# A change to a kernel

A Trainium2 kernel in Tile for eight cores. Each change is traced through the code before it is run; then its result is given, and at the end why.

## The inputs

From the reference program:

~~~python
kernel_name = 'mk_sandwich_d2_jaxref_r8_72d48a'
~~~

The reference program's inputs, by name, type and shape, before any split over the cores:

~~~text
L0_attn_x: bfloat16 [8, 512, 128]
L0_attn_ln1_w: bfloat16 [6, 128]
L0_attn_ln1_b: bfloat16 [6, 128]
L0_attn_wq: bfloat16 [6, 128, 128]
L0_attn_wk: bfloat16 [6, 128, 128]
L0_attn_wv: bfloat16 [6, 128, 128]
L0_attn_wo: bfloat16 [6, 128, 128]
L0_attn_bo: bfloat16 [6, 128]
L0_attn_ln2_w: bfloat16 [6, 128]
L0_attn_ln2_b: bfloat16 [6, 128]
L0_attn_w1: bfloat16 [6, 128, 512]
L0_attn_w2: bfloat16 [6, 512, 128]
L0_ffn_W_fc: bfloat16 [512, 128]
L0_ffn_W_proj: bfloat16 [128, 512]
L1_attn_Win: bfloat16 [128, 128]
L1_attn_bin_: bfloat16 [128]
L1_attn_A_log: bfloat16 [128, 64]
L1_attn_B: bfloat16 [128, 64]
L1_attn_C: bfloat16 [128, 64]
L1_attn_Dp: bfloat16 [128]
L1_attn_dt: bfloat16 [128]
L1_attn_Wout: bfloat16 [128, 128]
L1_attn_bout: bfloat16 [128]
L1_ffn_W_r: bfloat16 [128, 128]
L1_ffn_W_k: bfloat16 [128, 128]
L1_ffn_W_v: bfloat16 [128, 128]
L1_ffn_mu_r: bfloat16 [128]
L1_ffn_mu_k: bfloat16 [128]
~~~

## The kernel

This version passes the check below.

~~~python
import math
import numpy as np
import ml_dtypes
import concourse.bass as bass
import concourse.tile as tile
from concourse import mybir
F = mybir.ActivationFunctionType
A = mybir.AluOpType
AX = mybir.AxisListType
BF = mybir.dt.bfloat16
F32 = mybir.dt.float32
F32R = mybir.dt.float32r
DEPTH = 6
NLIM, QLIM = 70.0, 12.0
GROUP = [list(range(8))]
SH = ("core_a", "core_b", "hbm")
def input_shard_spec():
    return {
        "L0_attn_x": (SH, None, None),
        "L1_attn_A_log": (SH, None),
        "L1_attn_B": (SH, None),
        "L1_attn_C": (SH, None),
        "L1_attn_Dp": (SH,),
        "L1_attn_dt": (SH,),
    }
def _spike_thresholds():
    def count(y):
        m, c = 0.0, 0
        for _ in range(5):
            m = 0.9 * m + y - (1.0 if m > 1.0 else 0.0)
            c += m > 1.0
        return c
    th = []
    for k in range(1, 6):
        lo, hi = 0.0, 4.0
        for _ in range(80):
            mid = 0.5 * (lo + hi)
            lo, hi = (lo, mid) if count(mid) >= k else (mid, hi)
        th.append(hi)
    return th
def _consts():
    bf = ml_dtypes.bfloat16
    eye = np.eye(128, dtype=np.float32)
    cen = eye - 1.0 / 128
    blk = np.kron(np.eye(8), np.ones((16, 16))).astype(np.float32)
    small = np.concatenate([eye, cen, blk, 0.5 * cen, np.kron(np.eye(8), np.ones((16, 1)))], axis=1).astype(bf)
    p = np.arange(128)
    f = np.arange(512)
    l = 4 * p[:, None] + np.arange(4)[None, :]
    th = 2 * np.pi * (f + 0.25) / 512
    ang = l[:, :, None] * th[None, None, :]
    fwd = np.stack([np.cos(ang), np.sin(ang)], axis=1).reshape(128, 2 * 4 * 512).astype(bf)
    fp = (np.arange(4)[None, :] * 128 + p[:, None])
    lc = 4 * (np.arange(512) % 128) + np.arange(512) // 128
    ang2 = (2 * np.pi * (fp + 0.25) / 512)[:, :, None] * lc[None, None, :]
    inv = (np.stack([np.cos(ang2), np.sin(ang2)], axis=1) / 512).reshape(128, 2 * 4 * 512).astype(bf)
    return small, fwd, inv
def kernel(tc, ins, outs):
    nc = tc.nc
    small_np, fwd_np, inv_np = _consts()
    small_d = nc.inline_tensor(small_np, name="c_small")
    fwd_d = nc.inline_tensor(fwd_np, name="c_fwd")
    inv_d = nc.inline_tensor(inv_np, name="c_inv")
    TH = _spike_thresholds()
    H2 = range(2)
    with (
        tc.sbuf_pool(name="cst", bufs=1) as cst,
        tc.sbuf_pool(name="wrk", bufs=2) as wrk,
        tc.psum_pool(name="ps", bufs=1) as ps,
        nc.allow_low_precision(reason="bf16 branches"),
        nc.allow_non_contiguous_dma("weights"),
    ):
        V, S, G, T = nc.vector, nc.scalar, nc.gpsimd, nc.tensor
        def mm(out, lhsT, rhs, start=True, stop=True, **k):
            return T.matmul(out, lhsT, rhs, start=start, stop=stop, skip_group_check=True, **k)
        def bank(name, dt=F32, w=512):
            return ps.tile([128, w], dt, name=name, tag="w", bufs=5)
        def bgbank(name, dt=F32, w=512):
            return ps.tile([128, w], dt, name=name, tag="bg", bufs=1)
        def flat(ap):
            return ap.rearrange("p a b -> p (a b)")
        S.preload_act_table_set("natural_log_exp_and_others")
        def D(out, in_):
            nc.sync.dma_start(out=out, in_=in_)
        x0 = cst.tile([128, 4, 128], BF, name="x0")
        D(x0[:], ins["L0_attn_x"][0].rearrange("(p t) c -> p t c", t=4))
        small = cst.tile([128, 520], BF, name="small")
        D(small[:], small_d[:, :])
        I, C, BLK, CH, HB = small[:, 0:128], small[:, 128:256], small[:, 256:384], small[:, 384:512], small[:, 512:520]
        rowsA = cst.tile([12, 128], BF, name="rowsA")
        rowsB = cst.tile([22, 128], BF, name="rowsB")
        wqkv = cst.tile([128, 6, 3, 128], BF, name="wqkv")
        wo2 = cst.tile([128, 6, 5, 128], BF, name="wo2")
        w1 = cst.tile([128, 6, 512], BF, name="w1")
        L = lambda n: ins["L0_attn_" + n]
        D(rowsA[0:6, :], L("ln1_w")[:, :])
        for j, n in enumerate(("wq", "wk", "wv")):
            D(wqkv[:, 0, j, :], L(n)[0])
        D(rowsA[6:12, :], L("ln1_b")[:, :])
        D(rowsB[0:6, :], L("ln2_w")[:, :])
        D(rowsB[6:12, :], L("ln2_b")[:, :])
        D(rowsB[12:18, :], L("bo")[:, :])
        D(wo2[:, 0, 0, :], L("wo")[0])
        D(w1[:, 0, :], L("w1")[0])
        D(wo2[:, 0, 1:5, :], L("w2")[0].rearrange("(b f) c -> f b c", b=4))
        for k, n in enumerate(("L1_attn_bout", "L1_ffn_mu_r", "L1_ffn_mu_k", "L1_attn_bin_")):
            D(rowsB[18 + k:19 + k, :], ins[n][:].unsqueeze(0))
        for j, n in enumerate(("wq", "wk", "wv")):
            D(wqkv[:, 1:6, j, :], L(n)[1:6].rearrange("i p c -> p i c"))
        D(wo2[:, 1:6, 0, :], L("wo")[1:6].rearrange("i p c -> p i c"))
        D(w1[:, 1:6, :], L("w1")[1:6].rearrange("i p c -> p i c"))
        for i in range(1, DEPTH):
            D(wo2[:, i, 1:5, :], L("w2")[i].rearrange("(b f) c -> f b c", b=4))
        binr = cst.tile([1, 128], BF, name="binr")
        D(binr[:], ins["L1_attn_bin_"][:].unsqueeze(0))
        dpr = cst.tile([1, 16], BF, name="dpr")
        D(dpr[:], ins["L1_attn_Dp"][:].unsqueeze(0))
        ssm = cst.tile([8, 3, 2, 64], BF, name="ssm")
        for k, n in enumerate(("A_log", "B", "C")):
            D(ssm[:, k], ins["L1_attn_" + n].rearrange("(h d) n -> d h n", h=2))
        dtt = cst.tile([8, 2], BF, name="dtt")
        D(dtt[:], ins["L1_attn_dt"][:].rearrange("(h d) -> d h", h=2))
        fcw = cst.tile([128, 4, 128], BF, name="fcw")
        D(fcw[:], ins["L0_ffn_W_fc"].rearrange("(b f) c -> f b c", b=4))
        pjw = cst.tile([128, 512], BF, name="pjw")
        D(pjw[:], ins["L0_ffn_W_proj"][:, :])
        sq5 = cst.tile([128, 5, 128], BF, name="sq5")
        for k, n in enumerate(("L1_attn_Win", "L1_attn_Wout", "L1_ffn_W_r", "L1_ffn_W_k", "L1_ffn_W_v")):
            D(sq5[:, k], ins[n][:, :])
        fwd = cst.tile([128, 2, 4, 512], BF, name="fwd")
        D(fwd[:].rearrange("p a b c -> p (a b c)"), fwd_d[:, :])
        inv = cst.tile([128, 2, 4, 512], BF, name="inv")
        D(inv[:].rearrange("p a b c -> p (a b c)"), inv_d[:, :])
        def const(name, v, dt=F32, w=1):
            t = cst.tile([128, w], dt, name=name)
            V.memset(t[:], v)
            return t
        eps = const("eps", 1e-5)
        eps25 = const("eps25", 25e-5)
        eps4 = const("eps4", 4e-5)
        oc = const("oc", 1.0 / 128, BF)
        o1 = const("o1", 1.0, BF, 128)
        nth = cst.tile([128, 5], F32, name="nth")
        for k in range(5):
            V.memset(nth[:, k:k + 1], -float(TH[k]))
        bs = cst.tile([128, 4, 6], F32, name="bs")
        mv = cst.tile([128, 4, 2], F32, name="mv")
        lv0 = cst.tile([128, 4], F32, name="lv0")
        rs0 = cst.tile([128, 4], F32, name="rs0")
        h0 = cst.tile([128, 4, 128], F32R, name="h0")
        for h in H2:
            sl = slice(2 * h, 2 * h + 2)
            for t in (2 * h, 2 * h + 1):
                V.bn_stats(bs[:, t, :], x0[:, t, :])
            for t in (2 * h, 2 * h + 1):
                V.bn_aggr(mv[:, t, :], bs[:, t, :])
            S.activation(lv0[:, sl], mv[:, sl, 1], F.Ln, bias=eps[:, 0:1])
            S.activation(rs0[:, sl], lv0[:, sl], F.Exp, scale=-0.5)
        Ir = cst.tile([128, 128], F32R, name="Ir")
        V.tensor_copy(Ir[:], I)
        for t in range(4):
            V.tensor_scalar(h0[:, t, :], x0[:, t, :], mv[:, t, 0:1], rs0[:, t:t + 1], op0=A.subtract, op1=A.mult)
        Z = [ps.tile([128, 512], F32, name=f"Z{h}", tag="Z", bufs=2) for h in H2]
        def enter():
            for h in H2:
                for t in range(2):
                    mm(Z[h][:, t * 128:t * 128 + 128], h0[:, 2 * h + t, :], Ir[:], start=t == 0)
        enter()
        ZA = [z[:, 0:256] for z in Z]
        def columns(rows, n, name):
            p = bgbank(name + "_p", BF, 1024)
            T.transpose(p[:, 0:n], rows[:], I[0:n, 0:n])
            v = cst.tile([128, n], F32, name=name)
            V.tensor_copy(v[:], p[:, 0:n])
            b = cst.tile([128, n], BF, name=name + "b")
            V.tensor_copy(b[:], p[:, 0:n])
            return v, b
        vA, vAb = columns(rowsA, 12, "vA")
        def ln(h, src, cb=None, out=None, fine=False, e=eps):
            cp = wrk.tile([128, 256], F32 if fine else BF, name="cp", tag=f"cp{h}{fine}")
            sq = wrk.tile([128, 256], BF, name="sq", tag=f"sq{h}")
            def copy():
                if cb is None:
                    V.tensor_copy(cp[:], src)
                else:
                    V.tensor_scalar(cp[:], src, cb, None, op0=A.add)
            if True:
                S.activation(sq[:], src, F.Square, bias=0.0 if cb is None else cb)
                copy()
            else:
                copy()
                V.tensor_tensor(sq[:], cp[:], cp[:], op=A.mult)
            r = bank("lnr")
            for t in range(2):
                mm(r[:, 256 + t:257 + t], sq[:, t * 128:t * 128 + 128], oc[:])
            spare = bank("spare")
            for _ in range(6):
                mm(spare[:, 0:128], I, sq[:, 0:128])
            lv = wrk.tile([128, 2], F32, name="lv", tag=f"lv{h}")
            S.activation(lv[:], r[:, 256:258], F.Ln, bias=e[:, 0:1])
            rs = wrk.tile([128, 2], F32R if fine else BF, name="rs", tag=f"rs{h}{fine}")
            S.activation(rs[:], lv[:], F.Exp, scale=-0.5)
            for t in range(2):
                mm(r[:, t * 128:t * 128 + 128], rs[:, t:t + 1].to_broadcast([128, 128]), Ir[:] if fine else I)
            if out is None:
                out = wrk.tile([128, 256], F32R if fine else BF, name="xn", tag=f"xn{h}{fine}")[:]
            a, b = cp[:], r[:, 0:256]
            if len(out.shape) == 3:
                a, b = (v.rearrange("p (a b) -> p a b", a=2) for v in (a, b))
            V.tensor_tensor(out, a, b, op=A.mult)
            return out
        If = cst.tile([128, 128], F32, name="If")
        G.tensor_copy(If[:], I)
        bqs = cst.tile([128, 6, 4], F32, name="bqs")
        def prep_a(i):
            wf = cst.tile([128, 3, 128], BF, name=f"wf{i}")
            E = V if i == 0 else G
            E.tensor_scalar(flat(wf[:]), flat(wqkv[:, i]), vA[:, i:i + 1], 1.0, op0=A.mult, op1=A.mult)
            pb = bgbank("pq")
            mm(pb[:, 0:1], wqkv[:, i, 0, :], vAb[:, 6 + i:7 + i])
            mm(pb[:, 1:2], wqkv[:, i, 2, :], vAb[:, 6 + i:7 + i])
            sqw = wrk.tile([128, 256], BF, name="sqw")
            G.tensor_tensor(sqw[:], flat(wf[:])[:, 0:256], flat(wf[:])[:, 0:256], op=A.mult)
            bq = bqs[:, i, :]
            V.tensor_copy(bq[:, 0:2], pb[:, 0:2])
            return dict(wf=wf, bq=bq, sqw=sqw)
        def prep_b(i, d, cb):
            E = V if i == 0 else G
            l2w, l2b, bo = vBs[0][:, i:i + 1], vBs[1][:, 6 + i:7 + i], vBs[1][:, 12 + i:13 + i]
            woc = cst.tile([128, 5, 128], BF, name=f"woc{i}")
            smm = wrk.tile([128, 5], F32, name="smm")
            if i == 0:
                sm = wrk.tile([128, 5], F32, name="sm")
                V.tensor_reduce(sm[:], wo2[:, i], axis=AX.X, op=A.add)
                V.tensor_scalar(smm[:], sm[:], 1.0 / 128, None, op0=A.mult)
                V.tensor_tensor(woc[:], wo2[:, i], smm[:].unsqueeze(2).to_broadcast([128, 5, 128]), op=A.subtract)
            else:
                tr = wrk.tile([128, 5, 128], F32, name="tr")
                src, k, at = wo2[:, i], 64, 0
                while k >= 1:
                    dst = tr[:, :, at:at + k]
                    G.tensor_tensor(dst, src[:, :, 0:k], src[:, :, k:2 * k], op=A.add)
                    src, at, k = dst, at + k, k // 2
                G.tensor_scalar(smm[:].unsqueeze(2), src, 1.0 / 128, 1.0, op0=A.mult, op1=A.mult)
                G.tensor_tensor(woc[:], wo2[:, i], smm[:].unsqueeze(2).to_broadcast([128, 5, 128]), op=A.subtract)
            w1f = cst.tile([128, 512], BF, name=f"w1f{i}")
            E.tensor_scalar(w1f[:], w1[:, i], l2w, 0.99, op0=A.mult, op1=A.mult)
            pb = bgbank("pb")
            for k in range(2):
                mm(pb[:, 10 + k:11 + k], d["sqw"][:, k * 128:k * 128 + 128], o1[:, 0:1])
            V.tensor_copy(d["bq"][:, 2:4], pb[:, 10:12])
            for b in range(4):
                mm(pb[:, b:b + 1], w1[:, i, b * 128:b * 128 + 128], l2b)
            b1 = cst.tile([128, 4], F32, name=f"b1{i}")
            V.tensor_scalar(b1[:], pb[:, 0:4], 0.99, None, op0=A.mult)
            bb = wrk.tile([128, 5], BF, name="bb")
            V.tensor_copy(bb[:, 0:4], pb[:, 0:4])
            V.tensor_copy(bb[:, 4:5], d["bq"][:, 1:2])
            mm(pb[:, 8:9], woc[:, 0, :], bb[:, 4:5], stop=False)
            mm(pb[:, 8:9], C, bo, start=False)
            for b in range(4):
                mm(pb[:, 9:10], woc[:, 1 + b, :], bb[:, b:b + 1], start=b == 0, stop=b == 3)
            cbs = cst.tile([128, 2], F32, name=f"cbs{i}")
            if cb is None:
                V.tensor_copy(cbs[:, 0:1], pb[:, 8:9])
            else:
                V.tensor_tensor(cbs[:, 0:1], pb[:, 8:9], cb, op=A.add)
            V.scalar_tensor_tensor(cbs[:, 1:2], pb[:, 9:10], 0.01, cbs[:, 0:1], op0=A.mult, op1=A.add)
            pt = bgbank("pt", BF, 1024)
            for b in range(4):
                T.transpose(pt[:, b * 128:b * 128 + 128], w1[:, i, b * 128:b * 128 + 128], I)
            w1t = wrk.tile([128, 512], BF, name="w1t")
            S.activation(w1t[:], pt[:, 0:512], F.Copy)
            pl = bgbank("pl")
            for b in range(4):
                mm(pl[:, 0:128], w1t[:, b * 128:b * 128 + 128], woc[:, 1 + b, :], start=b == 0, stop=b == 3)
            lin = cst.tile([128, 128], BF, name=f"lin{i}")
            V.tensor_scalar(lin[:], pl[:, 0:128], l2w, 0.01, op0=A.mult, op1=A.mult)
            d.update(w1f=w1f, woc=woc, b1=b1, lin=lin, ca=cbs[:, 0:1], cf=cbs[:, 1:2])
        P = [prep_a(0)]
        vs = [cst.tile([128, 2, 128], BF, name=f"vs{h}") for h in H2]
        vBs = []
        def layer(i, safe=False, between=None):
            d = P[i]
            wf = d["wf"]
            cb = P[i - 1]["cf"] if i else None
            kq, vp, ek, eq = [], [], [], []
            xs = [ln(h, ZA[h], cb) for h in H2]
            if safe:
                km = wrk.tile([128, 3], F32, name="km")
                for h in H2:
                    kT = bank("kT")
                    mm(kT[:, 0:256], wf[:, 1, :], xs[h])
                    V.tensor_reduce(km[:, h:h + 1], kT[:, 0:256], axis=AX.X, op=A.max, negate=True)
                V.tensor_tensor(km[:, 2:3], km[:, 0:1], km[:, 1:2], op=A.min)
                dk = wrk.tile([128, 128], BF, name="dk")
                V.tensor_scalar(dk[:], I, km[:, 2:3], None, op0=A.mult)
                dq = wrk.tile([128, 128], BF, name="dq")
                V.tensor_scalar(dq[:], I, d["bq"][:, 0:1], None, op0=A.mult)
            for h in H2:
                x = xs[h]
                q, v = bank("kq"), bank("vp")
                kq.append(q), vp.append(v)
                e1 = wrk.tile([128, 256], BF, name="eq", tag=f"eq{h}")
                e2 = wrk.tile([128, 256], BF, name="ek", tag=f"ek{h}")
                eq.append(e1), ek.append(e2)
                def qside():
                    mm(q[:, 256:512], wf[:, 0, :], x, start=h == 0)
                    if safe:
                        qt = bank("qt")
                        for t in range(2):
                            mm(qt[:, t * 128:t * 128 + 128], x[:, t * 128:t * 128 + 128], wf[:, 0, :], start=t == 0)
                            mm(qt[:, t * 128:t * 128 + 128], o1[:], dq[:], start=False)
                        nm = wrk.tile([128, 16], F32, name="nm")
                        V.tensor_reduce(nm[:], qt[:, 0:256].rearrange("p (a b) -> p a b", b=16), axis=AX.X, op=A.max, negate=True)
                        nme = wrk.tile([128, 16, 16], BF, name="nme")
                        V.tensor_copy(nme[:], nm[:].unsqueeze(2).to_broadcast([128, 16, 16]))
                        for t in range(2):
                            mm(q[:, 256 + t * 128:384 + t * 128], flat(nme[:, 8 * t:8 * t + 8, :]), I, start=False)
                    return lambda: S.activation(e1[:], q[:, 256:512], F.Exp, bias=d["bq"][:, 0:1])
                def kside():
                    for t in range(2):
                        mm(q[:, t * 128:t * 128 + 128], x[:, t * 128:t * 128 + 128], wf[:, 1, :], start=h == 1 and t == 0)
                        if safe:
                            mm(q[:, t * 128:t * 128 + 128], o1[:], dk[:], start=False)
                    return lambda: S.activation(e2[:], q[:, 0:256], F.Exp)
                order = (qside, kside) if h == 0 else (kside, qside)
                acts = [f() for f in order]
                for a in acts:
                    a()
                for t in range(2):
                    mm(v[:, t * 128:t * 128 + 128], x[:, t * 128:t * 128 + 128], wf[:, 2, :], start=t == 0)
                V.tensor_copy(flat(vs[h][:]), v[:, 0:256])
            if between is not None:
                between()
            cx = bank("cx")
            for h in H2:
                for t in range(2):
                    mm(cx[:, 0:128], vs[h][:, t, :], ek[h][:, t * 128:t * 128 + 128], start=h == 0 and t == 0)
            for h in H2:
                for t in range(2):
                    mm(cx[:, 128:129], ek[h][:, t * 128:t * 128 + 128], o1[:, 0:1], start=False)
            cm = wrk.tile([128, 128], BF, name="cm")
            V.tensor_tensor(cm[:], cx[:, 0:128], BLK, op=A.mult)
            rk = wrk.tile([128, 1], F32, name="rk")
            V.reciprocal(rk[:], cx[:, 128:129])
            mm(cx[:, 256:384], cm[:], d["woc"][:, 0, :], start=False)
            M = wrk.tile([128, 128], BF, name="M")
            V.tensor_scalar(M[:], cx[:, 256:384], rk[:, 0:1], 1.0, op0=A.mult, op1=A.mult)
            for h in H2:
                for t in range(2):
                    mm(vp[h][:, 256 + 8 * t:264 + 8 * t], eq[h][:, t * 128:t * 128 + 128], HB, start=t == 0)
                r_ = wrk.tile([128, 16], F32, name="rq", tag=f"rq{h}")
                V.reciprocal(r_[:], vp[h][:, 256:272])
                x_ = wrk.tile([128, 16, 16], BF, name="rse", tag=f"rse{h}")
                V.tensor_copy(x_[:], r_[:].unsqueeze(2).to_broadcast([128, 16, 16]))
                for t in range(2):
                    mm(vp[h][:, t * 128:t * 128 + 128], flat(x_[:, 8 * t:8 * t + 8, :]), I, start=False)
                n_ = wrk.tile([128, 256], BF, name="qn", tag=f"qn{h}")
                V.tensor_tensor(n_[:], eq[h][:], vp[h][:, 0:256], op=A.mult)
                mm(ZA[h], M[:], n_[:], start=False)
            xs = [ln(h, ZA[h], d["ca"]) for h in H2]
            for h in H2:
                x = xs[h]
                hss = []
                for b in range(4):
                    hp = bank("hp")
                    mm(hp[:, 0:256], d["w1f"][:, b * 128:b * 128 + 128], x)
                    hs = wrk.tile([128, 256], BF, name="hs", tag=f"hs{h}", bufs=4)
                    if b == 1 or (b == 3 and h == 0):
                        V.tensor_scalar(hs[:], hp[:, 0:256], d["b1"][:, b:b + 1], 0.0, op0=A.add, op1=A.max)
                    else:
                        S.activation(hs[:], hp[:, 0:256], F.Relu, bias=d["b1"][:, b:b + 1])
                    hss.append(hs)
                mm(ZA[h], d["lin"][:], x, start=False)
                for b in range(4):
                    mm(ZA[h], d["woc"][:, 1 + b, :], hss[b][:], start=False)
        def first():
            vBs.extend(columns(rowsB, 22, "vB"))
            prep_b(0, P[0], None)
        for i in range(DEPTH):
            layer(i, between=first if i == 0 else None)
            if i + 1 < DEPTH:
                P.append(prep_a(i + 1))
                prep_b(i + 1, P[i + 1], P[i]["cf"])
        g4 = cst.tile([128, 4], F32, name="g4")
        gb = cst.tile([128, 6], F32, name="gb")
        G.tensor_tensor(gb[:], bqs[:, :, 0], bqs[:, :, 0], op=A.mult)
        V.tensor_reduce(g4[:, 0:1], gb[:], axis=AX.X, op=A.max)
        V.tensor_reduce(g4[:, 1:2], bqs[:, :, 2:4], axis=AX.XY, op=A.max)
        V.tensor_scalar(g4[:, 2:3], g4[:, 0:1], 1.0 / QLIM**2, None, op0=A.mult)
        V.scalar_tensor_tensor(g4[:, 3:4], g4[:, 1:2], 128.0 / NLIM**2, g4[:, 2:3], op0=A.mult, op1=A.max)
        gp = bgbank("gp")
        T.transpose(gp[0:1, 0:128], g4[:, 3:4], If[:])
        g1 = cst.tile([1, 2], F32, name="g1")
        V.tensor_reduce(g1[:, 0:1], gp[0:1, 0:128], axis=AX.X, op=A.max)
        gi = cst.tile([1, 1], mybir.dt.int32, name="gi")
        V.tensor_scalar(gi[:], g1[:, 0:1], 1.0, None, op0=A.is_gt)
        def transposed(src, n, name, dt=BF):
            p = bgbank(name + "_p", BF, 1024)
            for k in range(n):
                T.transpose(p[:, k * 128:k * 128 + 128], src(k), I)
            o = cst.tile([128, n * 128], dt, name=name)
            S.activation(o[:], p[:, 0:n * 128], F.Copy)
            return o
        fcT = transposed(lambda k: fcw[:, k, :], 4, "fcT", F32R)
        pjT = transposed(lambda k: pjw[:, k * 128:k * 128 + 128], 4, "pjT", F32R)
        s4 = transposed(lambda k: sq5[:, (0, 2, 3, 4)[k], :], 4, "s4")
        winT, wrT, wkT, wvT = (s4[:, k * 128:k * 128 + 128] for k in range(4))
        po = bgbank("po")
        mm(po[:, 0:128], sq5[:, 1, :], C)
        mm(po[:, 128:129], C, vBs[1][:, 18:19], start=False)
        mm(po[:, 256:384], o1[0:1, :], binr[:], start=False)
        woutT = cst.tile([128, 128], BF, name="woutT")
        V.tensor_copy(woutT[:], po[:, 0:128])
        boutc = cst.tile([128, 1], F32, name="boutc")
        V.tensor_copy(boutc[:], po[:, 128:129])
        binb = cst.tile([128, 128], BF, name="binb")
        V.tensor_copy(binb[:], po[:, 256:384])
        mixes = []
        for k, wt in ((19, wrT), (20, wkT)):
            a = cst.tile([128, 128], BF, name=f"mixa{k}")
            V.tensor_scalar(a[:], wt, vBs[0][:, k:k + 1], None, op0=A.mult)
            om = cst.tile([128, 1], F32, name=f"om{k}")
            V.tensor_scalar(om[:], vBs[0][:, k:k + 1], -1.0, 1.0, op0=A.mult, op1=A.add)
            b = cst.tile([128, 128], BF, name=f"mixb{k}")
            V.tensor_scalar(b[:], wt, om[:, 0:1], None, op0=A.mult)
            mixes.append((a, b))
        a1 = cst.tile([8, 2, 64], F32, name="a1")
        S.activation(a1[:], ssm[:, 0], F.Exp, scale=-1.0)
        dtb = dtt[:].unsqueeze(2).to_broadcast([8, 2, 64])
        ld = cst.tile([8, 2, 2, 64], F32, name="ld")
        V.tensor_tensor(ld[:, 0], a1[:], dtb, op=A.mult)
        cb = cst.tile([8, 2, 64], F32, name="cb")
        V.tensor_tensor(cb[:], ssm[:, 1], ssm[:, 2], op=A.mult)
        V.tensor_tensor(ld[:, 1], cb[:], dtb, op=A.mult)
        lt_p = bgbank("lt_p")
        for k in range(2):
            T.transpose(lt_p[:, 8 * k:8 * k + 8], ld[:, k].rearrange("d h n -> d (h n)"), If[0:8, 0:8])
        lt = cst.tile([128, 16], F32, name="lt")
        V.tensor_copy(lt[:], lt_p[:, 0:16])
        io = cst.tile([128, 128], F32, name="io")
        G.iota(io[:], [[4, 128]], base=0, channel_multiplier=0, allow_small_or_imprecise_dtypes=True)
        pw = cst.tile([128, 8, 128], F32, name="pw")
        G.tensor_tensor(pw[:], lt[:, 0:8].unsqueeze(2).to_broadcast([128, 8, 128]), io[:].unsqueeze(1).to_broadcast([128, 8, 128]), op=A.mult)
        pwe = cst.tile([128, 8, 128], F32R, name="pwe")
        for k in range(4):
            S.activation(pwe[:, 2 * k:2 * k + 2], pw[:, 2 * k:2 * k + 2], F.Exp, scale=-1.0)
        wq4 = cst.tile([128, 8, 2, 4], F32R, name="wq4")
        V.tensor_scalar(wq4[:].rearrange("p a b c -> p (a b c)"), io[:, 0:64], 0.0, None, op0=A.mult)
        eq4 = cst.tile([128, 4, 8], F32, name="eq4")
        for q in range(4):
            S.activation(eq4[:, q, :], lt[:, 0:8], F.Exp, scale=-float(q))
        for hh in range(2):
            sl = slice(64 * hh, 64 * hh + 64)
            for q in range(4):
                V.tensor_tensor(wq4[sl, :, hh, q], eq4[sl, q, :], lt[sl, 8:16], op=A.mult)
        kk_p = bgbank("kk_p")
        for dd in range(8):
            mm(kk_p[:, dd * 8:dd * 8 + 8], pwe[:, dd, :], wq4[:, dd].rearrange("p a b -> p (a b)"))
        kk = cst.tile([128, 4, 16], BF, name="kk")
        V.tensor_copy(kk[:].rearrange("p q (h d) -> p d h q", h=2), kk_p[:, 0:64].rearrange("p (d h q) -> p d h q", h=2, q=4))
        kf_p = bgbank("kf_p")
        for cs in range(2):
            for fb in range(4):
                sl = slice((cs * 4 + fb) * 16, (cs * 4 + fb) * 16 + 16)
                for q in range(4):
                    mm(kf_p[:, sl], fwd[:, cs, q, fb * 128:fb * 128 + 128], kk[:, q, :], start=q == 0, stop=q == 3 and cs == 1)
                if cs == 0:
                    mm(kf_p[:, sl], o1[0:1, :], dpr[:], start=False)
        kmine = cst.tile([128, 128], BF, name="kmine")
        V.tensor_copy(kmine[:], kf_p[:, 0:128])
        kall = cst.tile([128, 8, 128], BF, name="kall")
        with tc.collective(replica_groups=GROUP, shared_outs=[kall[:]], sems=1) as cc:
            (rk_,) = cc.sems
            n_ = cc.remote_dma_broadcast_einops(kall[:], kmine[:], remote_sem=rk_, repeat="R p f -> S p R f")
            cc.wait_inc(rk_, n_, acquire=[kall[:]])
        kv = kall[:].rearrange("p r (s d) -> p s r d", s=8)
        KRR = cst.tile([128, 4, 2, 128], BF, name="KRR")
        KII = cst.tile([128, 4, 2, 128], BF, name="KII")
        for cs in H2:
            G.tensor_copy(KRR[:, :, cs, :].rearrange("p s (r d) -> p s r d", r=8), kv[:, 0:4])
            G.tensor_copy(KII[:, :, cs, :].rearrange("p s (r d) -> p s r d", r=8), kv[:, 4:8])
        xt_p = bgbank("xt_p", BF, 1024)
        for t in range(4):
            T.transpose(xt_p[:, t * 128:t * 128 + 128], x0[:, t, :], I)
        x0T = cst.tile([128, 512], BF, name="x0T")
        V.tensor_copy(x0T[:], xt_p[:, 0:512])
        unsafe = nc.values_load(gi[0:1, 0:1], min_val=0, max_val=1)
        with tc.If(unsafe > 0):
            enter()
            for i in range(DEPTH):
                layer(i, safe=True)
        def keep(k, h, dt=F32R):
            return cst.tile([128, 256], dt, name=f"t{k}_{h}")[:]
        t1, t2, t3, XA = [], [], [], []
        for h in H2:
            t1.append(ln(h, ZA[h], P[5]["cf"], keep(1, h), fine=True))
            x = ps.tile([128, 512], F32, name=f"X{h}", tag="Z", bufs=2)
            mm(x[:, 0:256], C, x0T[:, h * 256:h * 256 + 256], stop=False)
            mm(x[:, 0:256], Ir[:], t1[h], start=False)
            XA.append(x[:, 0:256])
        h2s = [[], []]
        zs = [ln(h, XA[h], fine=True) for h in H2]
        for h in H2:
            z = zs[h]
            for b in range(4):
                hp = bank("hp2")
                mm(hp[:, 0:256], fcT[:, b * 128:b * 128 + 128], z)
                h2 = wrk.tile([128, 256], F32R, name="h2", tag=f"h2{h}", bufs=4)
                hr = wrk.tile([128, 256], F32, name="hr", tag=f"hr{h}")
                S.activation(hr[:], hp[:, 0:256], F.Relu)
                (G if b == 1 else V).tensor_tensor(h2[:], hr[:], hr[:], op=A.mult)
                h2s[h].append(h2)
        yp = [bank("yp") for h in H2]
        cn = [bank("cnt") for h in H2]
        for h in H2:
            for b in range(4):
                mm(yp[h][:, 0:256], pjT[:, b * 128:b * 128 + 128], h2s[h][b][:], start=b == 0, stop=b == 3)
        for k in range(5):
            for h in H2:
                sk = wrk.tile([128, 256], BF, name="sk", tag=f"sk{h}", bufs=3)
                if h == 0:
                    V.tensor_scalar(sk[:], yp[h][:, 0:256], float(TH[k]), None, op0=A.is_gt)
                else:
                    S.activation(sk[:], yp[h][:, 0:256], F.Sign, bias=nth[:, k:k + 1])
                mm(cn[h][:, 0:256], (C, CH)[h], sk[:], start=k == 0, stop=k == 4)
        for h in H2:
            t2.append(ln(h, cn[h][:, 0:256], None, keep(2, h), e=eps25))
            mm(XA[h], Ir[:], t2[h], start=False)
        u = wrk.tile([128, 4, 128], BF, name="u")
        zs = [ln(h, XA[h]) for h in H2]
        for h in H2:
            z = zs[h]
            up = bank("up")
            for t in range(2):
                mm(up[:, t * 128:t * 128 + 128], z[:, t * 128:t * 128 + 128], winT, start=t == 0)
            V.tensor_tensor(u[:, 2 * h:2 * h + 2], up[:, 0:256].rearrange("p (a b) -> p a b", a=2), binb[:].unsqueeze(1).to_broadcast([128, 2, 128]), op=A.add)
        ufs = [bank("uf") for g in H2]
        for g in H2:
            for fb in range(2):
                for cs in range(2):
                    at = (2 * fb + cs) * 128
                    for t in range(4):
                        f0 = (2 * g + fb) * 128
                        mm(ufs[g][:, at:at + 128], fwd[:, cs, t, f0:f0 + 128], u[:, t, :], start=t == 0 and fb == 0 and cs == 0)
        yts = [bank("yt") for h in H2]
        for g in H2:
            p = ufs[g]
            us = wrk.tile([128, 2, 2, 128], BF, name="us")
            S.activation(us[:].rearrange("p a b c -> p (a b c)"), p[:], F.Copy)
            pa = wrk.tile([128, 2, 2, 128], BF, name="pa")
            pb = wrk.tile([128, 2, 2, 128], BF, name="pb")
            V.tensor_tensor(pa[:], us[:], KRR[:, 2 * g:2 * g + 2], op=A.mult)
            V.tensor_tensor(pb[:], us[:], KII[:, 2 * g:2 * g + 2], op=A.mult)
            yr = wrk.tile([128, 2, 128], BF, name="yr")
            yi = wrk.tile([128, 2, 128], BF, name="yi")
            V.tensor_tensor(yr[:], pa[:, :, 0], pb[:, :, 1], op=A.subtract)
            V.tensor_tensor(yi[:], pa[:, :, 1], pb[:, :, 0], op=A.add)
            for cs, y in ((0, yr), (1, yi)):
                for h in H2:
                    for fb in range(2):
                        mm(yts[h][:, 0:256], y[:, fb, :], inv[:, cs, 2 * g + fb, h * 256:h * 256 + 256], start=g == 0 and cs == 0 and fb == 0)
        for h in H2:
            ys = wrk.tile([128, 256], BF, name="ys", tag=f"ys{h}")
            S.activation(ys[:], yts[h][:, 0:256], F.Copy)
            op_ = bank("op")
            mm(op_[:, 0:256], woutT[:], ys[:])
            t3.append(ln(h, op_[:, 0:256], boutc[:, 0:1], keep(3, h)))
            mm(XA[h], Ir[:], t3[h], start=False)
        z3 = wrk.tile([128, 4, 130], BF, name="z3")
        V.memset(z3[:, 3, 0:2], 0.0)
        for h in H2:
            ln(h, XA[h], None, z3[:, 2 * h:2 * h + 2, 2:130])
        cur = lambda s: z3[:, s, 2:130]
        prv = lambda s: z3[:, s - 1, 2:130] if s else z3[:, 3, 1:129]
        (ra, rb), (ka, kb) = mixes
        mine = [cst.tile([128, 256], BF, name=f"mine{h}") for h in H2]
        bsb, rps, ovs, st = [None, None], [None, None], [None, None], [None, None]
        for h in (1, 0):
            fo = bgbank("fo")
            for t in range(2):
                dst = fo[:, t * 128:t * 128 + 128]
                mm(dst, I, x0[:, 2 * h + t, :], start=t == 0)
                for tk in (t1, t2, t3):
                    mm(dst, tk[h][:, t * 128:t * 128 + 128], Ir[:], start=False)
            b_ = wrk.tile([128, 256], F32, name="bsb", tag=f"bsb{h}")
            S.activation(b_[:], fo[:, 0:256], F.Copy)
            bsb[h] = b_
        for h in (1, 0):
            rp, kp = bank("rp"), bank("kp")
            rps[h] = rp
            for t in range(2):
                s_ = 2 * h + t
                dst = kp[:, t * 128:t * 128 + 128]
                mm(dst, ka[:], cur(s_), start=t == 0)
                mm(dst, kb[:], prv(s_), start=False)
            for t in range(2):
                s_ = 2 * h + t
                dst = rp[:, t * 128:t * 128 + 128]
                mm(dst, cur(s_), ra[:], start=t == 0)
                mm(dst, prv(s_), rb[:], start=False)
            k2 = wrk.tile([128, 256], BF, name="k2", tag=f"k2{h}")
            kr = wrk.tile([128, 256], BF, name="kr", tag=f"kr{h}")
            S.activation(kr[:], kp[:, 0:256], F.Relu)
            V.tensor_tensor(k2[:], kr[:], kr[:], op=A.mult)
            rg = wrk.tile([128, 256], F32, name="rg", tag=f"rg{h}")
            S.activation(rg[:], rp[:, 0:256], F.Tanh, scale=0.5)
            vv = bank("vv")
            for t in range(2):
                mm(vv[:, t * 128:t * 128 + 128], k2[:, t * 128:t * 128 + 128], wvT, start=t == 0)
            ov = wrk.tile([128, 2, 128], F32, name="ov", tag=f"ov{h}")
            V.scalar_tensor_tensor(flat(ov[:]), rg[:], 1.0, vv[:, 0:256], op0=A.add, op1=A.mult)
            ovs[h] = ov
        S.preload_act_table_set("natural_log_exp_and_others")
        for h in (1, 0):
            ov = ovs[h]
            b6 = wrk.tile([128, 2, 6], F32, name="b6", tag=f"b6{h}")
            m2 = wrk.tile([128, 2, 2], F32, name="m2", tag=f"m2{h}")
            for t in range(2):
                V.bn_stats(b6[:, t, :], ov[:, t, :])
            for t in range(2):
                V.bn_aggr(m2[:, t, :], b6[:, t, :])
            l_ = wrk.tile([128, 2], F32, name="l4", tag=f"l4{h}")
            S.activation(l_[:], m2[:, :, 1], F.Ln, bias=eps4[:, 0:1])
            r_ = wrk.tile([128, 2], F32, name="r4", tag=f"r4{h}")
            S.activation(r_[:], l_[:], F.Exp, scale=-0.5)
            t4 = cst.tile([128, 2, 128], F32, name=f"t4_{h}")
            for t in range(2):
                V.tensor_scalar(t4[:, t, :], ov[:, t, :], m2[:, t, 0:1], r_[:, t:t + 1], op0=A.subtract, op1=A.mult)
            V.tensor_tensor(mine[h][:], flat(t4[:]), bsb[h][:], op=A.add)
        every = [cst.tile([128, 8, 256], BF, name=f"every{h}") for h in H2]
        with tc.collective(replica_groups=GROUP, shared_outs=[every[1][:], every[0][:]], sems=2) as cc:
            n_ = [cc.remote_dma_broadcast_einops(every[h][:], mine[h][:], remote_sem=cc.sems[h], repeat="R p f -> S p R f") for h in (1, 0)]
            for h in (1, 0):
                cc.wait_inc(cc.sems[h], n_[1 - h], acquire=[every[h][:]])
        for h in (1, 0):
            nc.sync.dma_start(out=outs[0].rearrange("b (p t) c -> p b t c", t=4)[:, :, 2 * h:2 * h + 2, :], in_=every[h][:].rearrange("p r (t c) -> p r t c", t=2))
~~~

## The check

Each version is built for the chip and then run in the instruction-level simulator with its race detector on. The run must end, and the outputs must be finite and agree with the reference within bounds. A version can fail by a data race, a semaphore race, a deadlock, NaN or inf, wrong values, a read of memory that it has not written, or a refusal by the build. The simulator fills memory that was never written with NaN and refuses most reads of bytes that still belong to an earlier tile. Tile gives a tile its slot at its first write; tiles of one tag take their slots in the order in which the code first writes them, while other ready work may be reordered; a deadlock over slots is found when the kernel is built. The race detector takes semaphore waits and drains, with what follows from them, as order. Queue order serves between TensorE's matmuls and transposes, except in the row-tile case below; on another engine it does not order a compute instruction's write after an earlier compute instruction's read, whatever the distance. It also counts as data races, when nothing orders them, two engines on one PSUM bank and 32-partition quadrant, reads included; two matmuls from different row tiles of one tiling mode into one bank and quadrant; and two Pool instructions in which different Q7 cores both read or both write the same 16 partitions, the cores being counted from each operand's start partition. A wait on an engine's compute instruction covers its earlier compute instructions. Most reads of SBUF or PSUM bytes last written under another tensor's name are refused, padding included.

## Change 1, to the kernel above

~~~diff
--- before.py
+++ after.py
@@ -486,149 +486,154 @@
             T.transpose(xt_p[:, t * 128:t * 128 + 128], x0[:, t, :], I)
         x0T = cst.tile([128, 512], BF, name="x0T")
         V.tensor_copy(x0T[:], xt_p[:, 0:512])
+        kept = {(k, h): cst.tile([128, 256], F32R, name=f"t{k}_{h}") for k in (1, 2, 3) for h in H2}
+        mine = [cst.tile([128, 256], BF, name=f"mine{h}") for h in H2]
+        def keep(k, h):
+            return kept[k, h][:]
+        def rest():
+            t1, t2, t3, XA = [], [], [], []
+            for h in H2:
+                t1.append(ln(h, ZA[h], P[5]["cf"], keep(1, h), fine=True))
+                x = ps.tile([128, 512], F32, name=f"X{h}", tag="Z", bufs=2)
+                mm(x[:, 0:256], C, x0T[:, h * 256:h * 256 + 256], stop=False)
+                mm(x[:, 0:256], Ir[:], t1[h], start=False)
+                XA.append(x[:, 0:256])
+            h2s = [[], []]
+            zs = [ln(h, XA[h], fine=True) for h in H2]
+            for h in H2:
+                z = zs[h]
+                for b in range(4):
+                    hp = bank("hp2")
+                    mm(hp[:, 0:256], fcT[:, b * 128:b * 128 + 128], z)
+                    h2 = wrk.tile([128, 256], F32R, name="h2", tag=f"h2{h}", bufs=4)
+                    hr = wrk.tile([128, 256], F32, name="hr", tag=f"hr{h}")
+                    S.activation(hr[:], hp[:, 0:256], F.Relu)
+                    (G if b == 1 else V).tensor_tensor(h2[:], hr[:], hr[:], op=A.mult)
+                    h2s[h].append(h2)
+            yp = [bank("yp") for h in H2]
+            cn = [bank("cnt") for h in H2]
+            for h in H2:
+                for b in range(4):
+                    mm(yp[h][:, 0:256], pjT[:, b * 128:b * 128 + 128], h2s[h][b][:], start=b == 0, stop=b == 3)
+            for k in range(5):
+                for h in H2:
+                    sk = wrk.tile([128, 256], BF, name="sk", tag=f"sk{h}", bufs=3)
+                    if h == 0:
+                        V.tensor_scalar(sk[:], yp[h][:, 0:256], float(TH[k]), None, op0=A.is_gt)
+                    else:
+                        S.activation(sk[:], yp[h][:, 0:256], F.Sign, bias=nth[:, k:k + 1])
+                    mm(cn[h][:, 0:256], (C, CH)[h], sk[:], start=k == 0, stop=k == 4)
+            for h in H2:
+                t2.append(ln(h, cn[h][:, 0:256], None, keep(2, h), e=eps25))
+                mm(XA[h], Ir[:], t2[h], start=False)
+            u = wrk.tile([128, 4, 128], BF, name="u")
+            zs = [ln(h, XA[h]) for h in H2]
+            for h in H2:
+                z = zs[h]
+                up = bank("up")
+                for t in range(2):
+                    mm(up[:, t * 128:t * 128 + 128], z[:, t * 128:t * 128 + 128], winT, start=t == 0)
+                V.tensor_tensor(u[:, 2 * h:2 * h + 2], up[:, 0:256].rearrange("p (a b) -> p a b", a=2), binb[:].unsqueeze(1).to_broadcast([128, 2, 128]), op=A.add)
+            ufs = [bank("uf") for g in H2]
+            for g in H2:
+                for fb in range(2):
+                    for cs in range(2):
+                        at = (2 * fb + cs) * 128
+                        for t in range(4):
+                            f0 = (2 * g + fb) * 128
+                            mm(ufs[g][:, at:at + 128], fwd[:, cs, t, f0:f0 + 128], u[:, t, :], start=t == 0 and fb == 0 and cs == 0)
+            yts = [bank("yt") for h in H2]
+            for g in H2:
+                p = ufs[g]
+                us = wrk.tile([128, 2, 2, 128], BF, name="us")
+                S.activation(us[:].rearrange("p a b c -> p (a b c)"), p[:], F.Copy)
+                pa = wrk.tile([128, 2, 2, 128], BF, name="pa")
+                pb = wrk.tile([128, 2, 2, 128], BF, name="pb")
+                V.tensor_tensor(pa[:], us[:], KRR[:, 2 * g:2 * g + 2], op=A.mult)
+                V.tensor_tensor(pb[:], us[:], KII[:, 2 * g:2 * g + 2], op=A.mult)
+                yr = wrk.tile([128, 2, 128], BF, name="yr")
+                yi = wrk.tile([128, 2, 128], BF, name="yi")
+                V.tensor_tensor(yr[:], pa[:, :, 0], pb[:, :, 1], op=A.subtract)
+                V.tensor_tensor(yi[:], pa[:, :, 1], pb[:, :, 0], op=A.add)
+                for cs, y in ((0, yr), (1, yi)):
+                    for h in H2:
+                        for fb in range(2):
+                            mm(yts[h][:, 0:256], y[:, fb, :], inv[:, cs, 2 * g + fb, h * 256:h * 256 + 256], start=g == 0 and cs == 0 and fb == 0)
+            for h in H2:
+                ys = wrk.tile([128, 256], BF, name="ys", tag=f"ys{h}")
+                S.activation(ys[:], yts[h][:, 0:256], F.Copy)
+                op_ = bank("op")
+                mm(op_[:, 0:256], woutT[:], ys[:])
+                t3.append(ln(h, op_[:, 0:256], boutc[:, 0:1], keep(3, h)))
+                mm(XA[h], Ir[:], t3[h], start=False)
+            z3 = wrk.tile([128, 4, 130], BF, name="z3")
+            V.memset(z3[:, 3, 0:2], 0.0)
+            for h in H2:
+                ln(h, XA[h], None, z3[:, 2 * h:2 * h + 2, 2:130])
+            cur = lambda s: z3[:, s, 2:130]
+            prv = lambda s: z3[:, s - 1, 2:130] if s else z3[:, 3, 1:129]
+            (ra, rb), (ka, kb) = mixes
+            bsb, rps, ovs, st = [None, None], [None, None], [None, None], [None, None]
+            for h in (1, 0):
+                fo = bgbank("fo")
+                for t in range(2):
+                    dst = fo[:, t * 128:t * 128 + 128]
+                    mm(dst, I, x0[:, 2 * h + t, :], start=t == 0)
+                    for tk in (t1, t2, t3):
+                        mm(dst, tk[h][:, t * 128:t * 128 + 128], Ir[:], start=False)
+                b_ = wrk.tile([128, 256], F32, name="bsb", tag=f"bsb{h}")
+                S.activation(b_[:], fo[:, 0:256], F.Copy)
+                bsb[h] = b_
+            for h in (1, 0):
+                rp, kp = bank("rp"), bank("kp")
+                rps[h] = rp
+                for t in range(2):
+                    s_ = 2 * h + t
+                    dst = kp[:, t * 128:t * 128 + 128]
+                    mm(dst, ka[:], cur(s_), start=t == 0)
+                    mm(dst, kb[:], prv(s_), start=False)
+                for t in range(2):
+                    s_ = 2 * h + t
+                    dst = rp[:, t * 128:t * 128 + 128]
+                    mm(dst, cur(s_), ra[:], start=t == 0)
+                    mm(dst, prv(s_), rb[:], start=False)
+                k2 = wrk.tile([128, 256], BF, name="k2", tag=f"k2{h}")
+                kr = wrk.tile([128, 256], BF, name="kr", tag=f"kr{h}")
+                S.activation(kr[:], kp[:, 0:256], F.Relu)
+                V.tensor_tensor(k2[:], kr[:], kr[:], op=A.mult)
+                rg = wrk.tile([128, 256], F32, name="rg", tag=f"rg{h}")
+                S.activation(rg[:], rp[:, 0:256], F.Tanh, scale=0.5)
+                vv = bank("vv")
+                for t in range(2):
+                    mm(vv[:, t * 128:t * 128 + 128], k2[:, t * 128:t * 128 + 128], wvT, start=t == 0)
+                ov = wrk.tile([128, 2, 128], F32, name="ov", tag=f"ov{h}")
+                V.scalar_tensor_tensor(flat(ov[:]), rg[:], 1.0, vv[:, 0:256], op0=A.add, op1=A.mult)
+                ovs[h] = ov
+            S.preload_act_table_set("natural_log_exp_and_others")
+            for h in (1, 0):
+                ov = ovs[h]
+                b6 = wrk.tile([128, 2, 6], F32, name="b6", tag=f"b6{h}")
+                m2 = wrk.tile([128, 2, 2], F32, name="m2", tag=f"m2{h}")
+                for t in range(2):
+                    V.bn_stats(b6[:, t, :], ov[:, t, :])
+                for t in range(2):
+                    V.bn_aggr(m2[:, t, :], b6[:, t, :])
+                l_ = wrk.tile([128, 2], F32, name="l4", tag=f"l4{h}")
+                S.activation(l_[:], m2[:, :, 1], F.Ln, bias=eps4[:, 0:1])
+                r_ = wrk.tile([128, 2], F32, name="r4", tag=f"r4{h}")
+                S.activation(r_[:], l_[:], F.Exp, scale=-0.5)
+                t4 = wrk.tile([128, 2, 128], F32, name="t4", tag=f"t4{h}")
+                for t in range(2):
+                    V.tensor_scalar(t4[:, t, :], ov[:, t, :], m2[:, t, 0:1], r_[:, t:t + 1], op0=A.subtract, op1=A.mult)
+                V.tensor_tensor(mine[h][:], flat(t4[:]), bsb[h][:], op=A.add)
         unsafe = nc.values_load(gi[0:1, 0:1], min_val=0, max_val=1)
-        with tc.If(unsafe > 0):
+        with tc.If(unsafe < 1) as cmp:
+            rest()
+        with cmp.Else():
             enter()
             for i in range(DEPTH):
                 layer(i, safe=True)
-        def keep(k, h, dt=F32R):
-            return cst.tile([128, 256], dt, name=f"t{k}_{h}")[:]
-        t1, t2, t3, XA = [], [], [], []
-        for h in H2:
-            t1.append(ln(h, ZA[h], P[5]["cf"], keep(1, h), fine=True))
-            x = ps.tile([128, 512], F32, name=f"X{h}", tag="Z", bufs=2)
-            mm(x[:, 0:256], C, x0T[:, h * 256:h * 256 + 256], stop=False)
-            mm(x[:, 0:256], Ir[:], t1[h], start=False)
-            XA.append(x[:, 0:256])
-        h2s = [[], []]
-        zs = [ln(h, XA[h], fine=True) for h in H2]
-        for h in H2:
-            z = zs[h]
-            for b in range(4):
-                hp = bank("hp2")
-                mm(hp[:, 0:256], fcT[:, b * 128:b * 128 + 128], z)
-                h2 = wrk.tile([128, 256], F32R, name="h2", tag=f"h2{h}", bufs=4)
-                hr = wrk.tile([128, 256], F32, name="hr", tag=f"hr{h}")
-                S.activation(hr[:], hp[:, 0:256], F.Relu)
-                (G if b == 1 else V).tensor_tensor(h2[:], hr[:], hr[:], op=A.mult)
-                h2s[h].append(h2)
-        yp = [bank("yp") for h in H2]
-        cn = [bank("cnt") for h in H2]
-        for h in H2:
-            for b in range(4):
-                mm(yp[h][:, 0:256], pjT[:, b * 128:b * 128 + 128], h2s[h][b][:], start=b == 0, stop=b == 3)
-        for k in range(5):
-            for h in H2:
-                sk = wrk.tile([128, 256], BF, name="sk", tag=f"sk{h}", bufs=3)
-                if h == 0:
-                    V.tensor_scalar(sk[:], yp[h][:, 0:256], float(TH[k]), None, op0=A.is_gt)
-                else:
-                    S.activation(sk[:], yp[h][:, 0:256], F.Sign, bias=nth[:, k:k + 1])
-                mm(cn[h][:, 0:256], (C, CH)[h], sk[:], start=k == 0, stop=k == 4)
-        for h in H2:
-            t2.append(ln(h, cn[h][:, 0:256], None, keep(2, h), e=eps25))
-            mm(XA[h], Ir[:], t2[h], start=False)
-        u = wrk.tile([128, 4, 128], BF, name="u")
-        zs = [ln(h, XA[h]) for h in H2]
-        for h in H2:
-            z = zs[h]
-            up = bank("up")
-            for t in range(2):
-                mm(up[:, t * 128:t * 128 + 128], z[:, t * 128:t * 128 + 128], winT, start=t == 0)
-            V.tensor_tensor(u[:, 2 * h:2 * h + 2], up[:, 0:256].rearrange("p (a b) -> p a b", a=2), binb[:].unsqueeze(1).to_broadcast([128, 2, 128]), op=A.add)
-        ufs = [bank("uf") for g in H2]
-        for g in H2:
-            for fb in range(2):
-                for cs in range(2):
-                    at = (2 * fb + cs) * 128
-                    for t in range(4):
-                        f0 = (2 * g + fb) * 128
-                        mm(ufs[g][:, at:at + 128], fwd[:, cs, t, f0:f0 + 128], u[:, t, :], start=t == 0 and fb == 0 and cs == 0)
-        yts = [bank("yt") for h in H2]
-        for g in H2:
-            p = ufs[g]
-            us = wrk.tile([128, 2, 2, 128], BF, name="us")
-            S.activation(us[:].rearrange("p a b c -> p (a b c)"), p[:], F.Copy)
-            pa = wrk.tile([128, 2, 2, 128], BF, name="pa")
-            pb = wrk.tile([128, 2, 2, 128], BF, name="pb")
-            V.tensor_tensor(pa[:], us[:], KRR[:, 2 * g:2 * g + 2], op=A.mult)
-            V.tensor_tensor(pb[:], us[:], KII[:, 2 * g:2 * g + 2], op=A.mult)
-            yr = wrk.tile([128, 2, 128], BF, name="yr")
-            yi = wrk.tile([128, 2, 128], BF, name="yi")
-            V.tensor_tensor(yr[:], pa[:, :, 0], pb[:, :, 1], op=A.subtract)
-            V.tensor_tensor(yi[:], pa[:, :, 1], pb[:, :, 0], op=A.add)
-            for cs, y in ((0, yr), (1, yi)):
-                for h in H2:
-                    for fb in range(2):
-                        mm(yts[h][:, 0:256], y[:, fb, :], inv[:, cs, 2 * g + fb, h * 256:h * 256 + 256], start=g == 0 and cs == 0 and fb == 0)
-        for h in H2:
-            ys = wrk.tile([128, 256], BF, name="ys", tag=f"ys{h}")
-            S.activation(ys[:], yts[h][:, 0:256], F.Copy)
-            op_ = bank("op")
-            mm(op_[:, 0:256], woutT[:], ys[:])
-            t3.append(ln(h, op_[:, 0:256], boutc[:, 0:1], keep(3, h)))
-            mm(XA[h], Ir[:], t3[h], start=False)
-        z3 = wrk.tile([128, 4, 130], BF, name="z3")
-        V.memset(z3[:, 3, 0:2], 0.0)
-        for h in H2:
-            ln(h, XA[h], None, z3[:, 2 * h:2 * h + 2, 2:130])
-        cur = lambda s: z3[:, s, 2:130]
-        prv = lambda s: z3[:, s - 1, 2:130] if s else z3[:, 3, 1:129]
-        (ra, rb), (ka, kb) = mixes
-        mine = [cst.tile([128, 256], BF, name=f"mine{h}") for h in H2]
-        bsb, rps, ovs, st = [None, None], [None, None], [None, None], [None, None]
-        for h in (1, 0):
-            fo = bgbank("fo")
-            for t in range(2):
-                dst = fo[:, t * 128:t * 128 + 128]
-                mm(dst, I, x0[:, 2 * h + t, :], start=t == 0)
-                for tk in (t1, t2, t3):
-                    mm(dst, tk[h][:, t * 128:t * 128 + 128], Ir[:], start=False)
-            b_ = wrk.tile([128, 256], F32, name="bsb", tag=f"bsb{h}")
-            S.activation(b_[:], fo[:, 0:256], F.Copy)
-            bsb[h] = b_
-        for h in (1, 0):
-            rp, kp = bank("rp"), bank("kp")
-            rps[h] = rp
-            for t in range(2):
-                s_ = 2 * h + t
-                dst = kp[:, t * 128:t * 128 + 128]
-                mm(dst, ka[:], cur(s_), start=t == 0)
-                mm(dst, kb[:], prv(s_), start=False)
-            for t in range(2):
-                s_ = 2 * h + t
-                dst = rp[:, t * 128:t * 128 + 128]
-                mm(dst, cur(s_), ra[:], start=t == 0)
-                mm(dst, prv(s_), rb[:], start=False)
-            k2 = wrk.tile([128, 256], BF, name="k2", tag=f"k2{h}")
-            kr = wrk.tile([128, 256], BF, name="kr", tag=f"kr{h}")
-            S.activation(kr[:], kp[:, 0:256], F.Relu)
-            V.tensor_tensor(k2[:], kr[:], kr[:], op=A.mult)
-            rg = wrk.tile([128, 256], F32, name="rg", tag=f"rg{h}")
-            S.activation(rg[:], rp[:, 0:256], F.Tanh, scale=0.5)
-            vv = bank("vv")
-            for t in range(2):
-                mm(vv[:, t * 128:t * 128 + 128], k2[:, t * 128:t * 128 + 128], wvT, start=t == 0)
-            ov = wrk.tile([128, 2, 128], F32, name="ov", tag=f"ov{h}")
-            V.scalar_tensor_tensor(flat(ov[:]), rg[:], 1.0, vv[:, 0:256], op0=A.add, op1=A.mult)
-            ovs[h] = ov
-        S.preload_act_table_set("natural_log_exp_and_others")
-        for h in (1, 0):
-            ov = ovs[h]
-            b6 = wrk.tile([128, 2, 6], F32, name="b6", tag=f"b6{h}")
-            m2 = wrk.tile([128, 2, 2], F32, name="m2", tag=f"m2{h}")
-            for t in range(2):
-                V.bn_stats(b6[:, t, :], ov[:, t, :])
-            for t in range(2):
-                V.bn_aggr(m2[:, t, :], b6[:, t, :])
-            l_ = wrk.tile([128, 2], F32, name="l4", tag=f"l4{h}")
-            S.activation(l_[:], m2[:, :, 1], F.Ln, bias=eps4[:, 0:1])
-            r_ = wrk.tile([128, 2], F32, name="r4", tag=f"r4{h}")
-            S.activation(r_[:], l_[:], F.Exp, scale=-0.5)
-            t4 = cst.tile([128, 2, 128], F32, name=f"t4_{h}")
-            for t in range(2):
-                V.tensor_scalar(t4[:, t, :], ov[:, t, :], m2[:, t, 0:1], r_[:, t:t + 1], op0=A.subtract, op1=A.mult)
-            V.tensor_tensor(mine[h][:], flat(t4[:]), bsb[h][:], op=A.add)
+            rest()
         every = [cst.tile([128, 8, 256], BF, name=f"every{h}") for h in H2]
         with tc.collective(replica_groups=GROUP, shared_outs=[every[1][:], every[0][:]], sems=2) as cc:
             n_ = [cc.remote_dma_broadcast_einops(every[h][:], mine[h][:], remote_sem=cc.sems[h], repeat="R p f -> S p R f") for h in (1, 0)]
~~~

### Trace

1. The diff, in its order.
   - `kept` is built before the branch: six `cst` tiles of [128, 256] F32R, names `t{k}_{h}`. `keep(k, h)` now returns `kept[k, h][:]`.
   - `mine` (two `cst` tiles, BF) moves up to the same place.
   - The tail from `t1, t2, t3, XA = [], [], [], []` to `V.tensor_tensor(mine[h][:], ...)` becomes the function `rest()`. Its PSUM tags are `Z` (bufs=2), `w` (bufs=5) and `bg` (bufs=1).
   - `t4` moves from `cst` (name `t4_{h}`) to `wrk` with tag `t4{h}`, bufs 2.
   - `tc.If(unsafe > 0)` becomes `tc.If(unsafe < 1) as cmp` holding `rest()`, and `cmp.Else()` holds `enter()`, six safe layers and `rest()`.
   - `every`, the collective and the output DMAs keep their place after the branch.

2. `kept` and `keep`. Each name is made once, in a dict comprehension outside both branches. The first write of `kept[1, 0]` is in `ln(..., keep(1, h), fine=True)`, by `V.tensor_tensor(out, a, b, op=A.mult)`; its readers are `mm(x[:, 0:256], Ir[:], t1[h], start=False)` and the `fo` matmuls, in the same call of `rest()`. In the other branch it is written again before it is read. The dtype is F32R, the default of the old `keep`. Same bytes per partition as before: 6 × 1024. Closed by the write inside each call.

3. `mine`. Both branches write all 256 columns of `mine[0]` and `mine[1]` through `V.tensor_tensor(mine[h][:], flat(t4[:]), bsb[h][:], op=A.add)`. The branches are exclusive on `unsafe`, which has `min_val=0, max_val=1`: 0 takes the If, 1 the Else. So the later `remote_dma_broadcast_einops(every[h][:], mine[h][:], ...)` reads written bytes on either path. Closed.

4. Polarity. `V.tensor_scalar(gi[:], g1[:, 0:1], 1.0, None, op0=A.is_gt)` gives 1 for the unsafe case. `unsafe < 1` is the safe case, where Z already holds the result of the fast layers, and `rest()` alone is right. The Else redoes `enter()`, whose t == 0 matmul has `start=True` on each Z bank, then the layers. The arithmetic is that of the former kernel on both paths. Closed.

5. `t4` in `wrk`. Two 1024-byte tiles in `cst` become two tags of two slots: 4 × 1024 bytes, a growth of 2 KiB. Under one `cst` name with one slot a second `rest()` would wait for the first, which could be released; the change avoids that anyway. Written by `V.tensor_scalar(t4[:, t, :], ...)` for t = 0, 1 before `flat(t4[:])` is read. Closed.

6. Tags `w` and `bg` in two calls of `rest()`. `yp` holds two, `cn` two, and `ln` on `cn` then takes `lnr` and `spare`. By then `yp`'s last reads (k = 4) precede it. This is the same sequence as before, and every tile made in one call is last read in that call: `rps` and `ovs` are local. So at the end of the If all five `w` slots and the `bg` slot can be released, with no accessor in the Else. Wrk tiles such as `z3` (two slots) and `u` are likewise local. Closed by the locality of the names in `rest()`.

7. Tag `Z`. Two slots, `bufs=2`. `Z = [ps.tile([128, 512], F32, name=f"Z{h}", tag="Z", bufs=2) for h in H2]` takes both at the first `enter()`. Before the branch the six layers read and accumulate in `ZA[h]`. PSUM has 8 banks: 5 for `w`, 1 for `bg`, 2 for `Z`. The Trainium skill gives 8 banks of 2 KiB per partition, so no ninth bank exists for a further `Z` slot.

8. Who else touches Z0 and Z1 now, in the order of the code?
   - If: `ln(0, ZA[0], ...)`, then `x = ps.tile(..., name="X0", tag="Z", bufs=2)` with its first write `mm(x[:, 0:256], C, x0T[...], stop=False)`; then `ln(1, ZA[1], ...)` and X1's first write.
   - Else: `enter()` writes `Z[h]`, with 2 matmuls per h; `layer(i, safe=True)` reads and accumulates `ZA[h]` for i = 0 to 5; then `rest()` reads `ZA[h]` again, and makes a second X0 and X1.
   So the last accessor of Z0 is the `ln(0, ZA[0], ...)` of the second `rest()`, in the Else.

9. Slot trace. Before the If: slots 0 and 1 are Z0 and Z1. In the If, X0 is the third tile of the tag and needs a slot at its first write. A release of a tile depends on all its accessors, and Z0's include those of the Else. The Else is traced after the If and follows it directly, and each block is scheduled as a unit, so nothing of it can be placed before the end of the If. X0's matmul waits for the release of Z0 or Z1; that release waits for the Else; the Else waits for the If to finish, of which X0's matmul is a part. That is a cycle.

10. Did the former kernel have this cycle? There the If held only `enter()` and layers on Z, and X0 came after it. Z0's last accessor was `ln(0, ZA[0], ...)` right before X0's first write, so slot 0 came free. X1 followed the second `ln` in the same way. The change moves an accessor of Z0 past X0's first write, which is the difference.

11. Could the exclusive branches break the cycle? At run time only one body executes, so a slot reassigned in the If would do no harm. The assignment, though, is made while building, from the tiles' accessors; no printed line tells the pool that Z0 dies at the end of the If path. Nor does `rest()` make its X tiles in another tag or reuse Z's own tile. The question stays with the cycle of step 9.

12. Remaining places. `S.preload_act_table_set(...)` inside the branch appears once per body; no memory is touched. `(G if b == 1 else V).tensor_tensor(h2[:], hr[:], hr[:], ...)` reads SBUF only, legal for Pool. `every` and its two semaphores are outside the branch, one wait each as before. No further fault there.

13. Weighing. Values, polarity, `kept`, `mine` and `t4` all close. The one fault is the tag `Z`: two slots held by Z0 and Z1, which the Else still uses, while X0 and X1 in the If ask for the same slots. It does not depend on the schedule or on input data, and would be met when the kernel is built. The forecast is a slot deadlock; the residual doubt is whether the builder treats the release of a tile separately per branch.

Verdict before the run: it deadlocks (chance of passing: 13 in 100).

### Result

The version deadlocked.

~~~text
concourse.bass_interp.DeadlockException: Deadlock detected!
Tile X0_1923 (needed by I-1924, InstMatmult from kernel.py::75) is waiting for a slot of tag 'Z' of pool 'ps' (bufs=2); all of that tag's slots are held by Z0_201, Z1_202.
Tile fo_2360 (needed by I-2361, InstMatmult from kernel.py::75) is waiting for a slot of tag 'bg' of pool 'ps' (bufs=1); all of that tag's slots are held by fo_2349.
If the tiles on a line above must be live at the same time, raise bufs= for their tag or give some of them another tag.
Core 0, ins I-1925, InstMatmult from kernel.py::75 deadlocked waiting for instruction I-1924, InstMatmult from kernel.py::75 to start in instruction I-1925
Core 0, ins I-1948, InstMatmult from kernel.py::75 deadlocked waiting for instruction I-1924, InstMatmult from kernel.py::75 to start in instruction I-1948
Core 0, ins I-1952, InstActivation from kernel.py::188 deadlocked waiting for instruction I-1925, InstMatmult from kernel.py::75 to complete in instruction I-1952
Core 0, ins I-1953, InstTensorCopy from kernel.py::184 deadlocked waiting for instruction I-1952, InstActivation from kernel.py::188 to complete in instruction I-1953
Core 0, ins I-1955, InstMatmult from kernel.py::75 deadlocked waiting for instruction I-1952, InstActivation from kernel.py::188 to complete in instruction I-1955
Core 0, ins I-1956, InstMatmult from kernel.py::75 deadlocked waiting for instruction I-1952, InstActivation from kernel.py::188 to complete in instruction I-1956
Core 0, ins I-1958, InstMatmult from kernel.py::75 deadlocked waiting for instruction I-1952, InstActivation from 
~~~

## Trying a fix

Step 9 found this fault: X0_1923 waits at I-1924 for tag 'Z', held by Z0_201 and Z1_202, which the Else still uses. The fo_2360 line follows from that stall. A repair must write X without a third slot; Z[h] is dead after its ln in rest().

~~~diff
--- before.py
+++ after.py
@@ -495,5 +495,5 @@
             for h in H2:
                 t1.append(ln(h, ZA[h], P[5]["cf"], keep(1, h), fine=True))
-                x = ps.tile([128, 512], F32, name=f"X{h}", tag="Z", bufs=2)
+                x = Z[h]
                 mm(x[:, 0:256], C, x0T[:, h * 256:h * 256 + 256], stop=False)
                 mm(x[:, 0:256], Ir[:], t1[h], start=False)
~~~

X now lives in the tile Z[h], so tag 'Z' has only its two tiles. The matmul with C starts by overwriting columns 0 to 255 after the reads of ln, and enter() in the Else starts afresh as well. PSUM stays at eight banks. What remains is doubt about faults the deadlock hid: tiles of the two branches sharing slots, and mine crossing the join. None looks likely. Chance of passing: 84 in 100.

The patched version passed the check.

The run confirms that no third tile of tag `Z` is needed and, as `bg` was left alone, that the `fo_2360` line followed from the first stall. It does not print which arm executed, and the patched version was not run on a chip. The patch cures the fault and gives up no part of the change: X already had to follow the reads of a Z tile. No other place needs mending.

## Why change 1 failed

The deciding rule is that Tile releases a tile only after all its accessors, those of the other arm included; steps 7 to 9 apply it to the two slots, and the message confirms it. Before the change, the code that makes `X0` and `X1` stood after the only arm that used the Z tiles, so the `ln` before each first write was the last access of its tile.

On a chip. The build stops while the instructions are being ordered, so no program exists and nothing reaches a chip.

The trace in hindsight. Steps 7 to 9 decided the case and hold: 5 + 1 + 2 = 8 banks, two `Z` slots, `X0` as third tile, and accessors of `Z0` left in the Else. Step 10 rightly explains why the former order worked. Step 13 left open whether a release is treated separately per arm; the message settles that doubt. The trace did not foresee the `bg` line, which went away with the first stall. The pass of the patched version brought up no second fault.

To carry over. When code that takes a slot of a full tag is moved into an If arm and its Else still uses the tiles holding those slots, list every accessor of the holders in both arms, because the slot is not freed before the last of them.
